# A change to a kernel

A Trainium2 kernel in Tile for eight cores. Each change is traced through the code before it is run; then its result is given, and at the end why.

## The inputs

From the reference program:

~~~python
kernel_name = 'mk_adj_ffn_d1_adj_r2_e0c368'
~~~

The reference program's inputs, by name, type and shape, before any split over the cores:

~~~text
x: bfloat16 [128, 64, 128]
adj: bfloat16 [64, 64]
L0_gnn_W1: bfloat16 [256, 128]
L0_gnn_b1: bfloat16 [256]
L0_gnn_g1: bfloat16 [256]
L0_gnn_be1: bfloat16 [256]
L0_gnn_W2: bfloat16 [128, 256]
L0_gnn_b2: bfloat16 [128]
L0_gnn_g2: bfloat16 [128]
L0_gnn_be2: bfloat16 [128]
L0_ffn_router_w: bfloat16 [8, 128]
L0_ffn_w1: bfloat16 [8, 341, 128]
L0_ffn_w2: bfloat16 [8, 128, 341]
L0_ffn_w3: bfloat16 [8, 341, 128]
~~~

## The kernel

This version passes the check below. Parts that the changes do not touch are left out, as marked.

~~~python
import concourse.bass as bass
import concourse.tile as tile
from concourse import mybir
from concourse.libnrt import PhysicalAddress, fabric_of
from concourse.replica_groups import get_dma_mask_from_physical, logical_to_physical_core_id
BF = mybir.dt.bfloat16
F32 = mybir.dt.float32
AF = mybir.ActivationFunctionType
ALU = mybir.AluOpType
AX = mybir.AxisListType
ET = mybir.EngineType
EPS = 1e-5
TOK = 1024
NT = 8
E, H, C = 8, 341, 128
T, Q = 11, 31
# ... lines 17 to 22 stand in the diff
    nc = tc.nc
    with (
        tc.sbuf_pool(name="const", bufs=1) as cp,
        tc.sbuf_pool(name="act", bufs=4) as wp,
        tc.psum_pool(name="ps", bufs=1) as pp,
        tc.manual_schedule(engines={ET.PE, ET.Activation, ET.DVE, ET.Pool, ET.SP}),
    ):
        body(tc, nc, ins, outs[0], cp, wp, pp)
def body(tc, nc, ins, out, cp, wp, pp):
    V, S, G, PE = nc.vector, nc.scalar, nc.gpsimd, nc.tensor
    group = [list(range(8))]
    def sb(shape, dt, name, pool=cp, **kw):
        return pool.tile(shape, dt, name=name, **kw)
    def psum(name, tag, dt):
        return pp.tile([128, 512 if dt is F32 else 1024], dt, name=name, tag=tag, bufs={"g": 6, "w": 1, "d": 1}[tag])
    def psg(name, dt=F32):
        return psum(name, "g", dt)
    def psw(name, dt=F32):
        return psum(name, "w", dt)
    def psd(name, dt=F32):
        return psum(name, "d", dt)
    x_tok = sb([128, NT, C], BF, "x_tok")
    adj = sb([128, 64], BF, "adj")
    xr = ins["x"].rearrange("b n c -> (b n) c").rearrange("(t p) c -> p t c", p=128)
    w1n = sb([128, 2, 128], BF, "w1n")
    w2n = sb([128, 256], BF, "w2n")
    rwn = sb([8, 128], BF, "rwn")
    bn = sb([128, 6], BF, "bn")
    nat = {nm: sb([KP, NG, T * C], BF, nm + "nat") for nm in ("w1", "w3")}
    nat["w2"] = sb([C, E, H], BF, "w2nat")
    for t in (0, 2):
        nc.sync.dma_start(out=x_tok[:, t:t + 2, :], in_=xr[:, t:t + 2, :])
    nc.sync.dma_start(out=w1n[:], in_=ins["L0_gnn_W1"].rearrange("(j p) c -> p j c", p=128))
    for t in (4, 6):
        nc.sync.dma_start(out=x_tok[:, t:t + 2, :], in_=xr[:, t:t + 2, :])
    nc.sync.dma_start(out=w2n[:], in_=ins["L0_gnn_W2"][:, :])
    nc.sync.dma_start(out=rwn[:], in_=ins["L0_ffn_router_w"][:, :])
    for nm in ("w1", "w3"):
        nc.sync.dma_start(
            out=nat[nm][:],
            in_=ins["L0_ffn_" + nm].rearrange("e h c -> (e h c)").rearrange("(g p f) -> p g f", g=NG, p=KP))
    rank = nc.sync.partition_id()
    epsc = sb([128, 1], F32, "epsc")
    V.memset(epsc[:], EPS)
    warm = sb([128, 1], F32, "warm")
    S.activation(warm[:], epsc[:], AF.Sqrt)
    ones_f = sb([128, 128], F32, "ones_f")
    id_f = sb([128, 128], F32, "id_f")
    id2 = sb([64, 2, 64], F32, "id2")
    a64 = sb([64, 2, 64], F32, "a64")
    mhalf = sb([128, 4], F32, "mhalf")
    V.memset(mhalf[:], -0.5)
    G.memset(ones_f[:], 1.0)
    G.affine_select(out=id_f[:], in_=ones_f[:], compare_op=ALU.is_equal, fill=0.0, base=0,
                    pattern=[[-1, 128]], channel_multiplier=1)
    G.dma_start(out=adj[:], in_=ins["adj"][:, :].unsqueeze(0).to_broadcast([2, 64, 64]))
    G.dma_start(out=bn[:, 0:2], in_=ins["L0_gnn_g1"].rearrange("(j p) -> p j", p=128))
    G.dma_start(out=bn[:, 2:4], in_=ins["L0_gnn_be1"].rearrange("(j p) -> p j", p=128))
    jmat = sb([128, 1], BF, "jmat")
    V.memset(jmat[:], 1.0 / C)
    ident = sb([128, 128], BF, "ident")
    V.tensor_copy(ident[:], id_f[:])
    offd = sb([128, 64], BF, "offd")
    for pb in (slice(0, 64), slice(64, 128)):
        V.tensor_scalar(offd[pb, :], id_f[pb, pb], -1.0, 1.0, ALU.mult, ALU.add)
    cmat = sb([128, 128], BF, "cmat")
    V.tensor_scalar(cmat[:], id_f[:], -1.0 / C, None, ALU.add)
    def keep_warm(ps, n):
        for _ in range(n):
            PE.matmul(ps[:, 0:128], lhsT=ident[:], rhs=ident[:], start=True, stop=True)
    idle0 = psw("idle0")
    keep_warm(idle0, 13)
    twice = lambda m: m.unsqueeze(1).to_broadcast([64, 2, 64])
    flat = lambda m: m.rearrange("p a b -> p (a b)")
    V.tensor_copy(id2[:], twice(id_f[0:64, 0:64]))
    dg = psg("dg")
    st = sb([128, NT, 6], F32, "st")
    mv = sb([128, NT, 2], F32, "mv")
    rstd = sb([128, NT], F32, "rstd")
    xTn = sb([128, 2, 512], BF, "xTn")
    w1T = sb([128, 256], BF, "w1T_gnn")
    w1c = sb([128, 256], BF, "w1c")
    w2T = sb([128, 264], BF, "w2T_gnn")
    gs = sb([128, NT, 256], BF, "gs")
# ... lines 107 to 116 left out
    def ln_sqrt(hf):
        sl = slice(4 * hf, 4 * hf + 4)
        S.activation(rstd[:, sl], mv[:, sl, 1], AF.Sqrt, bias=epsc[:, 0:1], scale=1.0)
    def ln_rec(hf):
        sl = slice(4 * hf, 4 * hf + 4)
        V.reciprocal(rstd[:, sl], rstd[:, sl])
    xT_ps = [psd("xT_ps0", BF), psg("xT_ps1", BF)]
    def x_trans(ts):
        for t in ts:
            PE.transpose(xT_ps[t // 4][:, t % 4 * 128:(t % 4 + 1) * 128], x_tok[:, t, :], ident[:])
    g_ps = {}
    def lin1(t):
        if t % 2 == 0:
            g_ps[t] = psg(f"g{t}")
        g = g_ps[t // 2 * 2][:, (t % 2) * 256:(t % 2) * 256 + 256]
        g_ps[t, 0] = g
        PE.matmul(g, lhsT=xTn[:, t // 4, (t % 4) * 128:(t % 4 + 1) * 128], rhs=w1c[:], start=True, stop=True)
    def lin1_out(t, eng):
        if eng is S:
            S.activation(gs[:, t, :], g_ps[t, 0], AF.Identity, scale=rstd[:, t:t + 1])
        else:
            eng.tensor_scalar(gs[:, t, :], g_ps[t, 0], rstd[:, t:t + 1], None, ALU.mult)
    x_trans(range(4))
    keep_warm(idle0, 1)
    wt_ps = psg("wt_ps", BF)
    for j in range(2):
        PE.transpose(wt_ps[:, j * 128:(j + 1) * 128], w1n[:, j, :], ident[:])
    keep_warm(idle0, 2)
    x_trans(range(4, 6))
    S.copy(xTn[:, 0, :], xT_ps[0][:, 0:512])
    for t in range(4):
        ln_stats(t)
    G.tensor_tensor(a64[:], twice(adj[0:64, :]), id2[:], ALU.add)
    for t in range(4):
        ln_aggr(t)
    ln_sqrt(0)
    V.scalar_tensor_tensor(junk[:], adj[:], 1.0, offd[:], ALU.mult, ALU.mult, accum_out=rsum[:])
    PE.matmul(dg[:, 0:1], lhsT=flat(a64[:]), rhs=ones_f[0:64, 0:1], start=True, stop=True)
    S.copy(w1T[:], wt_ps[:, 0:256])
    S.activation(dinv[:], dg[:, 0:1], AF.Sqrt, bias=rsum[:, 0:1], scale=1.0)
    ln_stats(4)
    ln_rec(0)
    for t in (5, 6):
        ln_stats(t)
    w1c_ps = psg("w1c_ps")
    PE.matmul(w1c_ps[:, 0:256], lhsT=cmat[:], rhs=w1T[:], start=True, stop=True)
    S.copy(w1c[:], w1c_ps[:, 0:256])
    x_trans(range(6, 8))
    keep_warm(psg("idle1"), 2)
    V.reciprocal(dinv[:], dinv[:])
    V.tensor_scalar(ahs[:, 1, :], a64[:, 0, :], dinv[0:64, 0:1], None, ALU.mult)
    ln_stats(7)
    for t in range(4, 8):
        ln_aggr(t)
    for t in range(4):
        lin1(t)
    ahT_ps = psw("ahT_ps")
    for b in range(2):
        PE.matmul(ahT_ps[:, 64 * b:64 * b + 64], lhsT=flat(ahs[:, 1 - b:3 - b, :]), rhs=id_f[0:64, 0:64],
                  start=True, stop=True)
    S.copy(xTn[:, 1, :], xT_ps[1][:, 0:512])
    lin1_out(0, S)
    lin1_out(1, S)
    lin1_out(2, V)
    lin1_out(3, V)
    ln_sqrt(1)
    S.activation(ahT[:], ahT_ps[:, 0:128], AF.Identity, scale=dinv[:, 0:1])
    S.dma_start(out=nat["w2"][:], in_=ins["L0_ffn_w2"].rearrange("e c h -> c e h"))
    ln_rec(1)
    for t in range(4, 8):
        lin1(t)
    for j in range(2):
        PE.transpose(wt_ps[:, 256 + j * 128:256 + (j + 1) * 128], w2n[:, j * 128:(j + 1) * 128], ident[:])
    PE.transpose(wt_ps[:, 512:520], rwn[:], ident[0:8, 0:8])
    for t in range(4, 8):
        lin1_out(t, S)
    S.copy(w2T[:], wt_ps[:, 256:520])
    h_ps = [[None, None], [None, None]]
    st1 = sb([128, 2, 2, 6], F32, "st1")
    for nh in range(2):
        for j in range(2):
            p = psg(f"h{j}{nh}")
            for t in range(4):
                PE.matmul(p[:, t * 128:(t + 1) * 128], lhsT=gs[:, 4 * nh + t, j * 128:(j + 1) * 128], rhs=ahT[:],
                          start=True, stop=True)
            V.bn_stats(st1[:, j, nh, :], p[:])
            h_ps[j][nh] = p
    G.dma_start(out=bn[:, 4:5], in_=ins["L0_gnn_g2"].rearrange("(j p) -> p j", p=128))
    G.dma_start(out=bn[:, 5:6], in_=ins["L0_gnn_be2"].rearrange("(j p) -> p j", p=128))
    xT = sb([128, 2, 512], BF, "xT")
    def reorder(eng, dst, src, **kw):
        d = dst.rearrange("c (a b p) -> c a p b", a=2, b=2)
        s = src.rearrange("c (a p b) -> c a p b", a=2, b=2)
        if kw:
# ... lines 211 to 229 stand in the diff
        with tc.collective(replica_groups=group, shared_outs=[rcv[:]], sems=1, stream=name) as cc:
            inc = cc.remote_dma_broadcast_einops(rcv[:], src, remote_sem=cc.sems[0], repeat="R p f -> S p R f")
            cc.wait_inc(cc.sems[0], inc, acquire=[rcv[:]])
        return rcv
    for hf in range(2):
        G.tensor_copy(xT[:, hf, :].rearrange("c (a b p) -> c a p b", a=2, b=2),
# ... lines 236 to 267 stand in the diff
    gm1 = sb([128, 2], F32, "gm1")
    bi1 = sb([128, 2], F32, "bi1")
    nbe1 = sb([128, 1], F32, "nbe1")
    V.tensor_scalar(nbe1[:], bnf[:, 3:4], -1.0, None, ALU.mult)
    for j in range(2):
        V.bn_aggr(mv1[:, j, :], r1[:, :, 12 * j:12 * j + 12])
    S.activation(sd1[:], mv1[:, :, 1], AF.Sqrt, bias=epsc[:, 0:1], scale=1.0)
    V.tensor_tensor(gm1[:], mv1[:, :, 0], bnf[:, 0:2], ALU.mult)
    V.scalar_tensor_tensor(bi1[:, 0:1], sd1[:, 0:1], bnf[:, 2:3], gm1[:, 0:1], ALU.mult, ALU.subtract)
    V.scalar_tensor_tensor(bi1[:, 1:2], sd1[:, 1:2], nbe1[:, 0:1], gm1[:, 1:2], ALU.mult, ALU.add)
    V.reciprocal(rs1[:], sd1[:])
# ... lines 279 to 285 stand in the diff
        S.activation(u[:, 0, sl], h_ps[0][nh][:], AF.Relu, bias=bi1[:, 0:1], scale=bnf[:, 0:1])
        V.tensor_scalar(u[:, 1, sl], h_ps[1][nh][:], bnf[:, 1:2], bi1[:, 1:2], ALU.mult, ALU.max)
    ob = sb([128, 2, 512], BF, "ob")
    st2 = sb([128, 2, 6], F32, "st2")
    mvl = sb([128, 2], F32, "mvl")
    nml = sb([128, 1], F32, "nml")
    o_ps = []
    for nh in range(2):
        p = psg(f"o{nh}")
        for j in range(2):
            PE.matmul(p[:], lhsT=w2s[:, j, :],
                      rhs=u[:, j, nh * 512:(nh + 1) * 512], start=(j == 0), stop=(j == 1))
        V.bn_stats(st2[:, nh, :], p[:])
# ... lines 299 to 323 stand in the diff
    s2 = sb([128, 1], F32, "s2")
    dmg = sb([128, 1], F32, "dmg")
# ... lines 326 to 334 stand in the diff
    V.scalar_tensor_tensor(dmg[:], mvl[:, 0:1], mv2[:, 0:1], bnf[:, 4:5], ALU.subtract, ALU.mult)
    V.reciprocal(rs2[:], sd2[:])
    V.scalar_tensor_tensor(t2b[:], dmg[:], rs2[:, 0:1], bnf[:, 5:6], ALU.mult, ALU.add)
    V.tensor_scalar(cms[:], cmg[:], rs2[:, 0:1], None, ALU.mult)
# ... lines 339 to 463 stand in the diff
    orow = out.rearrange("b n c -> (b n) c").rearrange("(r h a p b) c -> h a p r (b c)", r=8, h=2, a=2, b=2)
    def evac(hf, a0, a1):
        S.copy(yo[hf][:, a0 * 256:a1 * 256], y[hf][a0][:, 0:(a1 - a0) * 256])
    def send(cc, pieces):
        for arm in tc.SwitchCoreId([ET.Pool], n=128):
            r = arm.logical % 8
            dst = PhysicalAddress.from_phys(logical_to_physical_core_id(rank0(arm)))
            for k, hf, a0, a1 in pieces:
                cs = slice(a0 * 256, a1 * 256)
                g = gath[:, :, hf, cs]
                if r == 0:
                    if k == 0:
                        cc.wait_entry_barrier(synchronizes=[gath[:]])
                    cc.wait_inc(cc.sems[k], sum(
                        get_dma_mask_from_physical(logical_to_physical_core_id(arm.logical + q),
                                                   arm.pa.phys).bit_count() for q in range(1, 8)), acquire=[g])
                else:
                    cc.remote_dma(g[:, r, :], yo[hf][:, cs], remote_sem=cc.sems[k], pid=dst.pnc, routing_id=dst.rid,
                                  dma_engine_mask=get_dma_mask_from_physical(arm.pa.phys, dst.phys))
        pairs = [(hf, a, slice(a * 256, (a + 1) * 256)) for _, hf, a0, a1 in pieces for a in range(a0, a1)]
        with tc.If(rank == 0):
            for hf, a, ca in pairs:
# ... lines 486 to 593 stand in the diff
~~~

## The check

Each version is built for the chip and then run in the instruction-level simulator with its race detector on. The run must end, and the outputs must be finite and agree with the reference within bounds. A version can fail by a data race, a semaphore race, a deadlock, NaN or inf, wrong values, a read of memory that it has not written, or a refusal by the build. The simulator fills memory that was never written with NaN and refuses most reads of bytes that still belong to an earlier tile. Tile gives a tile its slot at its first write; tiles of one tag take their slots in the order in which the code first writes them, while other ready work may be reordered; a deadlock over slots is found when the kernel is built.

## Change 1, to the kernel above

~~~diff
--- before.py
+++ after.py
@@ -17,6 +17,8 @@
 NG = 2
 KP = 124
 NCH = NG * T
+HU = 114
+CAP = 64
 def input_shard_spec():
     return {"x": (("core_a", "core_b", "hbm"), None, None)}
 def kernel(tc, ins, outs):
@@ -211,19 +213,36 @@
             eng.activation(d, s, AF.Identity, **kw)
         else:
             eng.copy(d, s)
-    wT = {"w1": sb([128, NCH, KP], BF, "w1T"), "w3": sb([128, NCH, KP], BF, "w3T"), "w2": sb([KP, NCH, C], BF, "w2T")}
-    def wtrans(nm, j0, ps):
+    wT = {nm: sb([128, E, 3 * HU], BF, nm + "T") for nm in ("w1", "w3")}
+    w2p = sb([C, E, 3 * HU], BF, "w2p")
+    w2x = sb([HU, 3 * E, C], BF, "w2x")
+    for m in (wT["w1"], wT["w3"], w2p):
+        G.memset(m[:, :, H:], 0.0)
+    def wtrans(nm, j0):
+        ps = {0: psg, 16: psd, 8: psw}[j0](f"tp{nm}{j0}", BF)
         n = min(8, NCH - j0)
-        w, rows = (C, KP) if nm == "w2" else (KP, 128)
         for i in range(n):
             g, t = divmod(j0 + i, T)
-            if nm == "w2":
-                PE.transpose(ps[0:KP, i * w:(i + 1) * w], w2p[:, j0 + i, :, :].rearrange("c e q -> c (e q)"), ident[:])
-            else:
-                PE.transpose(ps[:, i * w:(i + 1) * w], nat[nm][:, g, t * C:(t + 1) * C], ident[0:KP, 0:KP])
-        def evac(eng, a=0, b=n):
-            d = wT[nm][:, j0 + a:j0 + b, :].rearrange("p a b -> p (a b)")
-            (S.copy if eng is S else V.tensor_copy)(d, ps[0:rows, a * w:b * w])
+            PE.transpose(ps[:, i * KP:(i + 1) * KP], nat[nm][:, g, t * C:(t + 1) * C], ident[0:KP, 0:KP])
+        def evac(eng):
+            for g in range(NG):
+                a, b = max(j0, g * T), min(j0 + n, g * T + T)
+                if a < b:
+                    d = wT[nm][:, 4 * g:4 * g + 4, (a - g * T) * Q:(b - g * T) * Q]
+                    (S.copy if eng is S else V.tensor_copy)(
+                        d.rearrange("c e (t q) -> c t e q", q=Q),
+                        ps[:, (a - j0) * KP:(b - j0) * KP].rearrange("c (t e q) -> c t e q", e=4, q=Q))
+        return evac
+    def w2_perm(e0, e1):
+        G.tensor_copy(w2p[:, e0:e1, 0:H].rearrange("c e (t q) -> c e t q", q=Q),
+                      nat["w2"][:, e0:e1, :].rearrange("c e (q t) -> c e t q", t=T))
+    def w2_trans(b, ps):
+        for i in range(8):
+            e, k = divmod(8 * b + i, 3)
+            PE.transpose(ps[0:HU, i * C:(i + 1) * C], w2p[:, e, k * HU:(k + 1) * HU], ident[:])
+        def evac(eng, a=0, z=8):
+            (S.copy if eng is S else V.tensor_copy)(
+                w2x[:, 8 * b + a:8 * b + z, :].rearrange("p a b -> p (a b)"), ps[0:HU, a * C:z * C])
         return evac
     def exchange(src, n, name):
         rcv = sb([128, 8, n], F32, name)
@@ -236,32 +255,33 @@
                       xTn[:, hf, :].rearrange("c (a p b) -> c a p b", a=2, b=2))
     rwc_ps = psw("rwc_ps")
     PE.matmul(rwc_ps[:, 0:8], lhsT=cmat[:], rhs=w2T[:, 256:264], start=True, stop=True)
-    rwf = sb([128, 8], F32, "rwf")
-    rwb = sb([128, 2, 8], BF, "rwb")
-    S.copy(rwf[:], rwc_ps[:, 0:8])
+    rwf = sb([128, 16], F32, "rwf")
+    rwb = sb([128, 2, 16], BF, "rwb")
+    S.copy(rwf[:, 0:8], rwc_ps[:, 0:8])
     r1 = exchange(st1[:].rearrange("p a b c -> p (a b c)"), 24, "bn1")
-    sel = sb([32, 32, Q], BF, "sel")
-    wtrans("w1", 0, psg("tp0", BF))(S)
-    ev = wtrans("w1", 16, psd("tp2", BF))
-    ev1 = wtrans("w1", 8, psw("tp1", BF))
+    G.tensor_copy(rwf[:, 8:16:2], rwf[:, 1:8:2])
+    G.tensor_copy(rwf[:, 9:16:2], rwf[:, 0:8:2])
+    wtrans("w1", 0)(S)
+    ev = wtrans("w1", 16)
+    ev1 = wtrans("w1", 8)
     ev1(S)
     ev(V)
-    ev3 = [wtrans("w3", 0, psd("tp3", BF)), wtrans("w3", 16, psg("tp5", BF)), wtrans("w3", 8, psw("tp4", BF))]
+    ev3 = [wtrans("w3", 0), wtrans("w3", 16), wtrans("w3", 8)]
     keep_warm(psg("idle3"), 8)
-    V.tensor_copy(rwb[:, 0, :], rwf[:])
     bnf = sb([128, 6], F32, "bnf")
     V.tensor_copy(bnf[:], bn[:])
+    V.tensor_copy(rwb[:, 0, :], rwf[:])
     V.tensor_tensor(rwb[:, 1, :], rwf[:], rwb[:, 0, :], ALU.subtract)
-    w2p = sb([C, NCH, 4, Q], BF, "w2p")
-    def w2_perm(j0, j1):
-        g, t0 = divmod(j0, T)
-        G.tensor_copy(w2p[:, j0:j1, :, :], nat["w2"][:, 4 * g:4 * g + 4, :]
-                      .rearrange("c e (q t) -> c t e q", t=T)[:, t0:t0 + j1 - j0, :, :])
     cmg = sb([128, 128], F32, "cmg")
-    rwg = sb([128, 8], F32, "rwg")
+    rwg = sb([128, 16], F32, "rwg")
     G.tensor_scalar(cmg[:], cmat[:], bnf[:, 4:5], 1.0, ALU.mult, ALU.mult)
     G.tensor_scalar(rwg[:], rwf[:], bnf[:, 4:5], 1.0, ALU.mult, ALU.mult)
-    w2_perm(0, 5)
+    upto = sb([128, 128], BF, "upto")
+    iot = sb([128, 2, CAP], BF, "iot")
+    G.affine_select(out=upto[:], in_=ones_f[:], compare_op=ALU.is_ge, fill=0.0, base=0,
+                    pattern=[[1, 128]], channel_multiplier=-1)
+    G.iota(iot[:], pattern=[[CAP, 2], [1, CAP]], base=1, channel_multiplier=0, allow_small_or_imprecise_dtypes=True)
+    w2_perm(0, 3)
     mv1 = sb([128, 2, 2], F32, "mv1")
     sd1 = sb([128, 2], F32, "sd1")
     rs1 = sb([128, 2], F32, "rs1")
@@ -279,7 +299,7 @@
     w2s = sb([128, 2, 128], BF, "w2s")
     for j in range(2):
         G.tensor_scalar(w2s[:, j, :], w2T[:, j * 128:(j + 1) * 128], rs1[:, j:j + 1], 1.0, ALU.mult, ALU.mult)
-    w2_perm(5, 11)
+    w2_perm(3, 5)
     u = sb([128, 2, TOK], BF, "u")
     for nh in range(2):
         sl = slice(nh * 512, (nh + 1) * 512)
@@ -299,25 +319,27 @@
         o_ps.append(p)
     r2 = exchange(st2[:].rearrange("p a b -> p (a b)"), 12, "bn2")
     ev3[2](S)
-    ev3[0](S)
-    xc = []
-    for hf in range(2):
-        p = psg(f"xc{hf}")
-        PE.matmul(p[:], lhsT=cmat[:], rhs=xT[:, hf, :], start=True, stop=False)
-        xc.append(p)
-    lg = psd("lg")
+    ev3[1](S)
+    xm = [psg("xm0"), psw("xm1")]
+    tile_of = lambda m, t: m[:, t // 4, (t % 4) * 128:(t % 4 + 1) * 128]
+    def centred(hf, src, w, start):
+        for i in range(4):
+            PE.matmul(xm[hf][:, i * 128:(i + 1) * 128], lhsT=tile_of(src, 4 * hf + i), rhs=w,
+                      start=start and i == 0, stop=False, skip_group_check=True)
     def logits(src, w, start):
         for i in range(8):
             for k in range(2):
-                PE.matmul(lg[:, i * 8:(i + 1) * 8], lhsT=src[:, i // 4, (i % 4) * 128:(i % 4 + 1) * 128],
-                          rhs=w[:, k, :], start=start and i == 0 and k == 0, stop=False, skip_group_check=True)
+                PE.matmul(lg[:, i * 8:(i + 1) * 8], lhsT=tile_of(src, i), rhs=w[:, k, i % 2 * 8:i % 2 * 8 + 8],
+                          start=start and i == 0 and k == 0, stop=False, skip_group_check=True)
+    for hf in range(2):
+        centred(hf, xT, cmat[:], True)
+    lg = psd("lg")
     logits(xT, rwb, True)
     V.bn_aggr(mvl[:], st2[:].rearrange("p a b -> p (a b)"))
     V.tensor_scalar(nml[:], mvl[:, 0:1], -1.0, None, ALU.mult)
     reorder(S, ob[:, 0, :], o_ps[0][:], bias=nml[:, 0:1], scale=1.0)
-    ev3[1](V)
-    w2_perm(11, 16)
-    w2_perm(16, 22)
+    ev3[0](V)
+    w2_perm(5, 6)
     mv2 = sb([128, 2], F32, "mv2")
     sd2 = sb([128, 1], F32, "sd2")
     rs2 = sb([128, 1], F32, "rs2")
@@ -326,9 +348,8 @@
     t2 = sb([128, 1], F32, "t2")
     t2b = sb([128, 1], BF, "t2b")
     cms = sb([128, 128], BF, "cms")
-    ct2 = sb([128, 1], F32, "ct2")
-    rsf = sb([128, 8], F32, "rsf")
-    rsb = sb([128, 2, 8], BF, "rsb")
+    rsf = sb([128, 16], F32, "rsf")
+    rsb = sb([128, 2, 16], BF, "rsb")
     V.bn_aggr(mv2[:], r2[:].rearrange("p a b -> p (a b)"))
     S.activation(sd2[:], mv2[:, 1:2], AF.Sqrt, bias=epsc[:, 0:1], scale=1.0)
     reorder(S, ob[:, 1, :], o_ps[1][:], bias=nml[:, 0:1], scale=1.0)
@@ -339,125 +360,166 @@
     G.tensor_scalar(rsf[:], rwg[:], rs2[:, 0:1], 1.0, ALU.mult, ALU.mult)
     G.tensor_copy(rsb[:, 0, :], rsf[:])
     G.tensor_tensor(rsb[:, 1, :], rsf[:], rsb[:, 0, :], ALU.subtract)
+    w2_perm(6, 8)
     V.scalar_tensor_tensor(t2[:], dmg[:], rs2[:, 0:1], bnf[:, 5:6], ALU.mult, ALU.add)
-    ct_ps = psg("ct_ps")
-    ev2 = wtrans("w2", 0, psg("tpw20", BF))
-    ev2b = wtrans("w2", 8, psw("tpw21", BF))
-    ev2(S, 4, 8)
+    V.tensor_tensor(s2[:], rs2[:], bnf[:, 4:5], ALU.mult)
     idle2 = psg("idle2")
-    PE.matmul(ct_ps[:, 0:1], lhsT=cmat[:], rhs=t2b[:], start=True, stop=True)
-    PE.matmul(xc[0][:], lhsT=cms[:], rhs=ob[:, 0, :], start=False, stop=True)
-    PE.matmul(xc[1][:], lhsT=cms[:], rhs=ob[:, 1, :], start=False, stop=True)
-    V.tensor_copy(ct2[:], ct_ps[:, 0:1])
-    V.tensor_tensor(s2[:], rs2[:], bnf[:, 4:5], ALU.mult)
-    ev2(V, 0, 4)
-    ev2b(V, 0, 4)
-    ev2b(V, 4, 8)
+    ev2 = [w2_trans(0, psg("tpw20", BF))]
+    t2row = t2b[:, 0:1].to_broadcast([128, 128])
+    def centred_t2(hf):
+        PE.matmul(xm[hf][:].rearrange("p (t c) -> p t c", t=4), lhsT=t2row,
+                  rhs=cmat[:].unsqueeze(1).to_broadcast([128, 4, 128]), start=False, stop=False, skip_group_check=True)
+    centred_t2(0)
+    centred(0, ob, cms[:], False)
     logits(ob, rsb, False)
-    PE.matmul(lg[:, 0:64].rearrange("p (t e) -> p t e", e=8), lhsT=t2b[:, 0:1].to_broadcast([128, 128]),
-              rhs=rwb[:, 0:1, :].to_broadcast([128, 8, 8]), start=False, stop=True, skip_group_check=True)
-    ev2c = wtrans("w2", 16, psw("tpw22", BF))
-    sq = [sb([128, 512], BF, f"sq{hf}") for hf in range(2)]
-    xcs = [sb([128, 512], F32, f"xcs{hf}") for hf in range(2)]
-    rs = sb([128, 4], F32, "rs")
+    PE.matmul(lg[:, 0:64].rearrange("p (t e) -> p t e", e=16), lhsT=t2row,
+              rhs=rwb[:, 0:1, :].to_broadcast([128, 4, 16]), start=False, stop=True, skip_group_check=True)
+    centred_t2(1)
+    centred(1, ob, cms[:], False)
+    ones_b = sb([128, 1], BF, "ones_b")
+    V.memset(ones_b[:], 1.0)
+    m8 = sb([128, 8, 8], F32, "m8")
+    mk = sb([128, 8, 8], BF, "mk")
+    posm = sb([128, 8, 8], BF, "posm")
+    flag = sb([1, 1], mybir.dt.int32, "flag")
+    lgv = lg[:, 0:64].rearrange("p (t e) -> p t e", e=8)
+    bc = lambda a: a.to_broadcast([128, 8, 8])
+    sqj = sb([128, 128], BF, "sqj")
+    ss = sb([128, 8], F32, "ss")
+    rs = sb([128, 8], F32, "rs")
     rr = sb([128, 8], F32, "rr")
-    rb = sb([128, 8], BF, "rb")
-    xhT = sb([128, 2, 512], BF, "xhT")
-    vr = [None, None]
-    rB = [None, None]
-    def ln2_var(hf):
-        vr[hf] = psg("vr0") if hf == 0 else psw("vr1")
+    xh = sb([128, NT, 128], BF, "xh")
+    zb = sb([128, 1], F32, "zb")
+    for hf in range(2):
         for t in range(4):
-            PE.matmul(vr[hf][:, t:t + 1], lhsT=sq[hf][:, t * 128:(t + 1) * 128], rhs=jmat[:], start=True, stop=True)
-    def ln2_bcast(hf):
-        rB[hf] = psg("rB0") if hf == 0 else psw("rB1")
-        for t in range(4):
-            PE.matmul(rB[hf][:, t * 128:(t + 1) * 128], lhsT=rb[:, 4 * hf + t:4 * hf + t + 1].to_broadcast([128, 128]),
-                      rhs=ident[:], start=True, stop=True)
-    def ln2_out(hf, c=slice(0, 512)):
-        V.tensor_tensor(xhT[:, hf, c], rB[hf][:, c], xcs[hf][:, c], ALU.mult)
-    dd, m8, d, th, den, ex, mk, em, em2 = ([sb([128, 4, 8], F32, f"{n}{h}") for h in range(2)]
-                                       for n in ("dd", "m8", "d", "th", "den", "ex", "mk", "em", "em2"))
-    gt = [sb([128, 4, 8], BF, f"gt{h}") for h in range(2)]
-    s12 = [sb([128, 4, 1], F32, f"s12{h}") for h in range(2)]
-    gtT = [sb([32, 128], BF, f"gtT{h}") for h in range(2)]
-    gB = sb([KP, 2, NG, 512], BF, "gB")
-    bc = lambda a: a.to_broadcast([128, 4, 8])
-    def gates_top(h):
-        for t in range(4):
-            V.max(m8[h][:, t, :], lg[:, 32 * h + 8 * t:32 * h + 8 * t + 8])
-    def gates_max(h):
-        l = lg[:, 32 * h:32 * h + 32].rearrange("p (t e) -> p t e", e=8)
-        V.tensor_tensor(dd[h][:], l, bc(m8[h][:, :, 0:1]), ALU.subtract)
-    def gates_mask(h):
-        l = lg[:, 32 * h:32 * h + 32].rearrange("p (t e) -> p t e", e=8)
-        V.tensor_tensor(mk[h][:], l, bc(m8[h][:, :, 1:2]), ALU.is_ge)
-    def gates_a(h):
-        V.tensor_tensor(d[h][:], dd[h][:], bc(rr[:, 4 * h:4 * h + 4].unsqueeze(2)), ALU.mult)
-        S.activation(th[h][:], d[h][:], AF.Tanh, bias=zb[:, 0:1], scale=0.5)
-    def gates_b(h):
-        V.tensor_scalar(den[h][:], th[h][:], -1.0, 1.0, ALU.mult, ALU.add)
-        V.reciprocal(den[h][:], den[h][:])
-        V.scalar_tensor_tensor(ex[h][:], th[h][:], 1.0, den[h][:], ALU.add, ALU.mult)
-        V.scalar_tensor_tensor(em2[h][:], mk[h][:], 1e-9, ex[h][:], ALU.add, ALU.mult)
-        V.tensor_tensor(em[h][:], ex[h][:], mk[h][:], ALU.mult)
-        V.tensor_reduce(s12[h][:, :, 0], em2[h][:], AX.X, ALU.add)
-        V.reciprocal(s12[h][:], s12[h][:])
-        V.tensor_tensor(gt[h][:], em[h][:], bc(s12[h][:]), ALU.mult)
-    def gates_t(h):
-        tp = psw(f"gtT_ps{h}", BF)
-        PE.transpose(tp[0:32, 0:128], gt[h][:].rearrange("p t e -> p (t e)"), ident[:])
-        V.tensor_copy(gtT[h][:], tp[0:32, 0:128])
-    def gates_c(h, g, eng):
-        gp = psg(f"gp{h}{g}")
-        for t in range(4):
-            k = t * 8 + 4 * g
-            PE.matmul(gp[0:KP, t * 128:(t + 1) * 128], lhsT=sel[:, k:k + 4, :].rearrange("p a b -> p (a b)"),
-                      rhs=gtT[h][:], start=True, stop=True)
-        (S.copy if eng is S else V.tensor_copy)(gB[:, h, g, :], gp[0:KP, :])
-        return gp
-    zb = sb([128, 1], F32, "zb")
-    vs = sb([128, 4], F32, "vs")
+            S.activation(sqj[:], xm[hf][:, t * 128:(t + 1) * 128], AF.Square, accum_out=ss[:, 4 * hf + t:4 * hf + t + 1])
+        S.activation(rs[:, 4 * hf:4 * hf + 4], ss[:, 4 * hf:4 * hf + 4], AF.Sqrt, bias=epsc[:, 0:1], scale=1.0 / C)
+    for t in range(8):
+        V.max(m8[:, t, :], lgv[:, t, :])
+    V.tensor_tensor(mk[:], lgv, bc(m8[:, :, 1:2]), ALU.is_ge)
+    V.reciprocal(rr[:, 0:4], rs[:, 0:4])
+    S.activation(zb[:], rs[:, 7:8], AF.Silu, scale=0.0)
+    keep_warm(idle2, 8)
+    pos = psg("pos")
+    PE.matmul(pos[:, 0:64], lhsT=upto[:], rhs=mk[:].rearrange("p t e -> p (t e)"), start=True, stop=True)
+    PE.matmul(pos[0:1, 64:128], lhsT=ones_b[:], rhs=mk[:].rearrange("p t e -> p (t e)"), start=True, stop=True)
+    V.tensor_tensor(posm[:], pos[:, 0:64].rearrange("p (t e) -> p t e", e=8), mk[:], ALU.mult)
+    def xhat(t, eng):
+        src = xm[t // 4][:, (t % 4) * 128:(t % 4 + 1) * 128]
+        if eng is S:
+            S.activation(xh[:, t, :], src, AF.Identity, scale=rr[:, t:t + 1])
+        else:
+            V.tensor_scalar(xh[:, t, :], src, rr[:, t:t + 1], None, ALU.mult)
+    oh = sb([128, NT, 8, CAP], BF, "oh")
+    xs = [sb([128, 4, 2, 4, CAP], BF, f"xs{h}") for h in range(2)]
+    def onehot(eng, t, rnd, dst):
+        eng.tensor_tensor(dst, iot[:, rnd:rnd + 1, :].to_broadcast([128, 8, CAP]),
+                          posm[:, t, :].unsqueeze(2).to_broadcast([128, 8, CAP]), ALU.is_equal)
+    def to_slots(t, m, dst, eng, nm):
+        p = psg(f"{nm}{t}")
+        PE.matmul(p[:], lhsT=xh[:, t, :], rhs=m.rearrange("p i k -> p (i k)"), start=True, stop=True)
+        for_s = dst[:, :, (t % 4) // 2, t % 2::2, :]
+        return lambda e=eng: (S.copy if e is S else V.tensor_copy)(
+            for_s, p[:].rearrange("c (a i k) -> c a i k", a=4, i=2))
+    dd, th, den, ex, em, em2 = (sb([128, 8, 8], F32, n) for n in ("dd", "th", "den", "ex", "em", "em2"))
+    gt = sb([128, 8, 8], BF, "gt")
+    s12 = sb([128, 8, 1], F32, "s12")
+    def gates_a():
+        V.tensor_tensor(dd[:], lgv, bc(m8[:, :, 0:1]), ALU.subtract)
+    def gates_b():
+        V.tensor_tensor(dd[:], dd[:], bc(rr[:].unsqueeze(2)), ALU.mult)
+        S.activation(th[:], dd[:], AF.Tanh, bias=zb[:, 0:1], scale=0.5)
+    def gates_c():
+        V.tensor_scalar(den[:], th[:], -1.0, 1.0, ALU.mult, ALU.add)
+        V.reciprocal(den[:], den[:])
+        V.scalar_tensor_tensor(ex[:], th[:], 1.0, den[:], ALU.add, ALU.mult)
+        V.scalar_tensor_tensor(em2[:], mk[:], 1e-9, ex[:], ALU.add, ALU.mult)
+        V.tensor_tensor(em[:], ex[:], mk[:], ALU.mult)
+        V.tensor_reduce(s12[:, :, 0], em2[:], AX.X, ALU.add)
+        V.reciprocal(s12[:], s12[:])
+        V.tensor_tensor(gt[:], em[:], bc(s12[:]), ALU.mult)
+    def gated(eng, t, dst, m):
+        eng.tensor_tensor(dst, m, gt[:, t, :].unsqueeze(2).to_broadcast([128, 8, CAP]), ALU.mult)
+    ohT = sb([128, NT, 4, 128], BF, "ohT")
+    def from_slots(t0, ms, dst, eng, nm):
+        p = psg(f"{nm}{t0}", BF)
+        for i, m in enumerate(ms):
+            for a in range(4):
+                PE.transpose(p[:, (4 * i + a) * 128:(4 * i + a + 1) * 128],
+                             m[:, 2 * a:2 * a + 2, :].rearrange("p i k -> p (i k)"), ident[:])
+        (S.copy if eng is S else V.tensor_copy)(dst.rearrange("p t a k -> p (t a k)"), p[:])
     x1T = sb([128, 2, 512], BF, "x1T")
     def resid(hf):
         G.tensor_scalar(x1T[:, hf, :], ob[:, hf, :], s2[:, 0:1], t2[:, 0:1], ALU.mult, ALU.add)
         G.tensor_tensor(x1T[:, hf, :], x1T[:, hf, :], xT[:, hf, :], ALU.add)
+    def up(src, n, nm):
+        p1 = psg(f"p1_{nm}_{n}")
+        p3 = psg(f"p3_{nm}_{n}")
+        for p, w in ((p1, "w1"), (p3, "w3")):
+            for i in range(2):
+                e, k = divmod(2 * n + i, 3)
+                x = src[:, e // 2, :, 1:3, :] if e % 2 else src[:, e // 2, :, 0:4:3, :]
+                PE.matmul(p[0:HU, i * 256:(i + 1) * 256].rearrange("p (s x k) -> p s x k", s=2, x=2),
+                          lhsT=wT[w][:, e, k * HU:(k + 1) * HU], rhs=x, start=True, stop=True)
+        s = sb([HU, 512], BF, "s", wp, bufs=6)
+        h = sb([HU, 512], BF, "h", wp, bufs=8)
+        def act():
+            S.activation(s[:], p1[0:HU, :], AF.Silu)
+        def fin():
+            V.tensor_tensor(h[:], p3[0:HU, :], s[:], ALU.mult)
+        return h, act, fin
+    def down(yb, h, n):
+        for i in range(2):
+            e, k = divmod(2 * n + i, 3)
+            for s in range(2):
+                o = (e % 2 * 2 + s) * 128
+                PE.matmul(yb[:, o:o + 128], lhsT=h[:, i * 256 + s * 128:i * 256 + (s + 1) * 128],
+                          rhs=w2x[:, 2 * n + i, :], start=(e % 2 == 0 and k == 0 and s == 0),
+                          stop=(k == 2), skip_group_check=True)
+    Y = [sb([128, 4, 2, 2, 128], BF, f"Y{h}") for h in range(2)]
+    def y_out(dst, a, yb):
+        S.copy(dst[0:64, a].rearrange("p x s c -> p (x s c)"), yb[0:64, :])
+        for x in range(2):
+            V.tensor_copy(dst[64:128, a, x].rearrange("p s c -> p (s c)"), yb[64:128, (1 - x) * 256:(2 - x) * 256])
+    def combine(bank, o, t, src, eps_, first, last):
+        for a in eps_:
+            PE.matmul(bank[:, o:o + 128], lhsT=ohT[:, t, a, :], rhs=src[:, a, t % 2, (t % 4) // 2, :],
+                      start=first and a == eps_[0], stop=False, skip_group_check=True)
+        if last:
+            PE.matmul(bank[:, o:o + 128], lhsT=tile_of(x1T, t), rhs=ident[:], start=False, stop=True,
+                      skip_group_check=True)
+    def overflow():
+        ohT2 = sb([128, 4, 4, 128], BF, "ohT2")
+        xs2 = sb([128, 4, 2, 4, CAP], BF, "xs2")
+        Y2 = sb([128, 4, 2, 2, 128], BF, "Y2")
+        for hf in range(2):
+            for t0 in (0, 2):
+                ms = []
+                for t in (4 * hf + t0, 4 * hf + t0 + 1):
+                    m = sb([128, 8, CAP], BF, "oh2", wp, bufs=2)
+                    onehot(V, t, RND2, m[:])
+                    to_slots(t, m[:], xs2, S, "e")()
+                    gated(V, t, m[:], m[:])
+                    ms.append(m)
+                from_slots(4 * hf + t0, ms, ohT2[:, t0:t0 + 2], S, "f")
+            for a in range(4):
+                hs = []
+                for n in range(3 * a, 3 * a + 3):
+                    h, act, fin = up(xs2, n, f"x{hf}")
+                    act()
+                    fin()
+                    hs.append((h, n))
+                yb = psg(f"z{hf}{a}")
+                for h, n in hs:
+                    down(yb, h, n)
+                y_out(Y2, a, yb)
+            cp_ = psg(f"cor{hf}")
+            for t in range(4):
+                for a in range(4):
+                    PE.matmul(cp_[:, t * 128:(t + 1) * 128], lhsT=Y2[:, a, t % 2, t // 2, :], rhs=ohT2[:, t, a, :],
+                              start=(t == 0 and a == 0), stop=(a == 3), skip_group_check=True)
+            V.tensor_tensor(x1T[:, hf, :], x1T[:, hf, :], cp_[:], ALU.add)
     y = {}
-    vv, hg = {}, {}
-    seq = [(hf, j) for hf in range(2) for j in range(NCH)]
-    NB = 14
-    def up(hf, j, copy):
-        p1 = psg(f"p1_{hf}_{j}")
-        p3 = psg(f"p3_{hf}_{j}")
-        for c in (slice(0, 256), slice(256, 512)) if (hf, j) == (0, 0) else (slice(0, 512),):
-            PE.matmul(p1[0:KP, c], lhsT=wT["w1"][:, j, :], rhs=xhT[:, hf, c], start=True, stop=True)
-            PE.matmul(p3[0:KP, c], lhsT=wT["w3"][:, j, :], rhs=xhT[:, hf, c], start=True, stop=True)
-        s = sb([KP, 512], BF, "s", wp, bufs=6)
-        h3 = sb([KP, 512], BF, "h3", wp, bufs=6) if copy else p3
-        v = sb([KP, 512], BF, "v", wp, bufs=NB)
-        def act():
-            S.activation(s[:], p1[0:KP, :], AF.Silu)
-            if copy:
-                S.copy(h3[:], p3[0:KP, :])
-        def fin(c=slice(0, 512)):
-            V.tensor_tensor(v[:, c], h3[0:KP, c], s[:, c], ALU.mult)
-            vv[hf, j] = v
-        return act, fin
-    def gate(i, c=slice(0, 512)):
-        hf, j = seq[i]
-        if c.start == 0:
-            hg[hf, j] = sb([KP, 512], BF, "hgt", wp, bufs=NCH + 4)
-        eng = V if i % 5 in (1, 3) or i == 0 or i >= 2 * NCH - 3 else G
-        eng.tensor_tensor(hg[hf, j][:, c], gB[:, hf, j // T, c], vv[hf, j][:, c], ALU.mult)
-    ybank = lambda hf, t: (y[hf][t // 2 if hf else 0], (t % 2 if hf else t) * 128)
-    def down(hf, j, t):
-        b, o = ybank(hf, t)
-        PE.matmul(b[:, o:o + 128], lhsT=hg[hf, j][:, t * 128:(t + 1) * 128], rhs=wT["w2"][:, j, :],
-                  start=(j == 0 and o == 0), stop=False, skip_group_check=True)
-    def down_x(hf, t):
-        b, o = ybank(hf, t)
-        PE.matmul(b[:, o:o + 128], lhsT=x1T[:, hf, t * 128:(t + 1) * 128], rhs=ident[:],
-                  start=False, stop=True, skip_group_check=True)
     yo = [sb([128, 512], BF, f"yo{hf}") for hf in range(2)]
     gath = sb([128, 8, 2, 512], BF, "gath")
     rank0 = lambda arm: arm.logical - arm.logical % 8
@@ -486,108 +548,91 @@
                 nc.sync.dma_start(out=orow[hf, a][:, 0:1, :], in_=yo[hf][:, ca].unsqueeze(1))
             for hf, a, ca in pairs:
                 nc.sync.dma_start(out=orow[hf, a][:, 1:8, :], in_=gath[:, 1:8, hf, ca])
+    ND = 12
+    RND1, RND2 = 0, 1
     def moe(cc):
-        done, fin_prev = 0, None
-        down_n = [0, 0]
-        def downs(i, lag, a):
-            if i - lag < down_n[a]:
-                return
-            h, k = seq[down_n[a]]
-            down_n[a] += 1
-            if k == 0 and h == 0 and a == 0:
-                y[0] = [psd("y0")]
-            if k == 0 and h == 1 and a == 0:
-                y[1] = [psw("y1a"), psd("y1b")]
-            for t in (2 * a, 2 * a + 1):
-                down(h, k, t)
-        for i, (hf, j) in enumerate(seq):
-            copy = i in (0, 2, 4) or (5 < i < 18 and i % 2 == 0) or (i >= 18 and i % 3 == 0)
-            act, fin = up(hf, j, copy)
-            if i == 3:
-                gates_t(0)
+        hs, fin_prev = {}, None
+        yb = {}
+        def downs(n):
+            hf, k = divmod(n, ND)
+            a = k // 3
+            if k % 3 == 0:
+                yb[hf, a] = (psd, psw)[a % 2](f"y{hf}{a}")
+            down(yb[hf, a], hs.pop(n), k)
+            if k % 3 == 2:
+                y_out(Y[hf], a, yb[hf, a])
+        def spread(n):
+            if n == 0:
+                ev2[0](V, 0, 4)
+                ev2[0](S, 4, 8)
+                gates_a()
+                V.reciprocal(rr[:, 4:8], rs[:, 4:8])
+                V.tensor_reduce(flag[:], pos[0:1, 64:128], AX.X, ALU.max)
+            if n == 1:
+                ev2.append(w2_trans(1, psg("tpw21", BF)))
+                ev2[1](S, 0, 4)
+                ev2[1](V, 4, 8)
+                gates_b()
+            if n == 2:
+                gates_c()
+                for t in range(4, 8):
+                    xhat(t, S if t % 2 else V)
+            if n in (3, 4, 5, 6):
+                onehot(V, n + 1, RND1, oh[:, n + 1])
+            if n == 3:
+                for t in range(4):
+                    gated(V if t in (1, 3) else G, t, oh_g[:, t], oh[:, t])
+                resid(0)
+                resid(1)
+            if n == 8:
+                for t in range(4, 8):
+                    gated(G, t, oh_g[:, t], oh[:, t])
+            if n == 4:
+                ev2.append(w2_trans(2, psg("tpw22", BF)))
+                ev2[2](S, 0, 4)
+                ev2[2](V, 4, 8)
+            if n in (5, 6, 7, 8):
+                to_slots(n - 1, oh[:, n - 1], xs[1], S if n % 2 else V, "d")()
+            if n in (9, 10, 16, 17):
+                t0 = {9: 0, 10: 2, 16: 4, 17: 6}[n]
+                from_slots(t0, [oh_g[:, t0], oh_g[:, t0 + 1]], ohT[:, t0:t0 + 2], S if n % 2 else V, "t")
+            if n == 11:
+                fv = nc.values_load(flag[0:1, 0:1], engines=[ET.PE, ET.Activation, ET.DVE, ET.Pool, ET.SP],
+                                    min_val=0, max_val=128,
+                                    skip_runtime_bounds_check_because="the number of a 128-token tile's tokens")
+                with tc.If(fv > OVER):
+                    overflow()
+            if n == 15:
+                y[0] = [psg("yt0")]
+                for t in range(4):
+                    combine(y[0][0], t * 128, t, Y[0], range(4), t == 0, True)
+                evac(0, 0, 2)
+                send(cc, [(0, 0, 0, 2)])
+        for n in range(2 * ND):
+            hf, k = divmod(n, ND)
+            h, act, fin = up(xs[hf], k, str(hf))
+            hs[n] = h
+            spread(n)
             act()
-            if i == 4:
-                gates_c(0, 0, S)
-            if i == 0:
-                ln2_var(1)
-                gates_b(0)
-                V.tensor_scalar(vs[:], vr[1][:, 0:4], EPS, None, ALU.add)
-                G.tensor_tensor(rr[:, 4:8], vs[:], mhalf[:], ALU.pow)
-                G.tensor_copy(rb[:, 4:8], rr[:, 4:8])
-                resid(1)
-            if i == 2 * NCH - 1:
-                gate(done)
-                done += 1
-            if fin_prev:
-                fin_prev()
-            fin_prev = fin
-            if i == 4:
-                gates_top(1)
-                gates_max(1)
-                gates_mask(1)
-                gate(0)
-                done = 1
-            if i == 5:
-                gates_a(1)
-            if i == 7:
-                gates_c(0, 1, S)
-                ln2_bcast(1)
-            if i == 8:
-                ln2_out(1)
-            if i == 10:
-                gates_b(1)
-            if i == 16:
-                gates_t(1)
-            if i in (18, 19):
-                gates_c(1, i - 18, S)
-            while i >= 4 and done < min(i - 1, 2 * i - 5):
-                gate(done)
-                done += 1
-            if i >= 5:
-                lag = min(8, 5 + (i - 5) // 3)
-                downs(i, lag, 0)
-                downs(i, lag if i < NCH + 8 else NCH, 1)
-                if i == NCH + 7:
-                    for t in range(4):
-                        down_x(0, t)
-                    evac(0, 0, 2)
-                    send(cc, [(0, 0, 0, 2)])
-        for c in (slice(0, 256), slice(256, 512)):
-            fin_prev(c)
-            for i in range(done, 2 * NCH):
-                gate(i, c)
-        while down_n[0] < 2 * NCH:
-            downs(99, 0, 0)
-            if down_n[0] < 2 * NCH:
-                downs(99, 0, 1)
+            fin()
+            if n >= 2:
+                downs(n - 2)
+        downs(2 * ND - 2)
+        downs(2 * ND - 1)
+        y[1] = [psg("yt1a"), psg("yt1b")]
         for a in range(2):
-            while down_n[a] < 2 * NCH:
-                downs(99, 0, a)
-            down_x(1, 2 * a)
-            down_x(1, 2 * a + 1)
+            for t in (4 + 2 * a, 5 + 2 * a):
+                combine(y[1][a], t % 2 * 128, t, Y[1], range(4), t % 2 == 0, True)
             evac(1, a, a + 1)
         send(cc, [(1, 1, 0, 1), (2, 1, 1, 2)])
-    S.activation(sq[0][:], xc[0][:], AF.Square, bias=ct2[:, 0:1], scale=1.0)
-    S.activation(xcs[1][:], xc[1][:], AF.Identity, bias=ct2[:, 0:1], scale=1.0)
-    V.tensor_scalar(xcs[0][:], xc[0][:], ct2[:, 0:1], None, ALU.add)
-    gates_top(0)
-    ln2_var(0)
-    S.activation(rs[:], vr[0][:, 0:4], AF.Sqrt, bias=epsc[:, 0:1], scale=1.0)
-    S.activation(zb[:], rs[:, 3:4], AF.Silu, scale=0.0)
-    with nc.allow_low_precision("scale of a bf16 activation"):
-        V.reciprocal(rb[:, 0:4], rs[:])
-    keep_warm(idle2, 8)
-    ln2_bcast(0)
-    keep_warm(idle2, 8)
-    V.reciprocal(rr[:, 0:4], rs[:])
-    gates_max(0)
-    gates_a(0)
-    for c in (slice(0, 256), slice(256, 512)):
-        ln2_out(0, c)
-    ev2c(V)
-    gates_mask(0)
-    G.tensor_tensor(sq[1][:], xcs[1][:], xcs[1][:], ALU.mult)
-    G.tensor_copy(sel[:], id_f[0:32, 0:32].unsqueeze(2).to_broadcast([32, 32, Q]))
-    resid(0)
+    OVER = CAP
+    oh_g = sb([128, NT, 8, CAP], BF, "oh_g")
+    for t in range(4):
+        xhat(t, S)
+    for t in range(4):
+        onehot(V, t, RND1, oh[:, t])
+    evs = [to_slots(t, oh[:, t], xs[0], S if t < 2 else V, "d") for t in range(4)]
+    for ev in evs:
+        ev()
     with tc.collective(replica_groups=group, shared_outs=[gath[:]], sems=3, stream="out") as cc:
         moe(cc)
~~~

### Trace

1. Hunks in order.
   - Constants `HU=114`, `CAP=64`.
   - `wT` becomes [128,8,342], with new `w2p`, `w2x` and pad memsets; `wtrans` picks its own PSUM tag.
   - `rwf`/`rwb`/`rwg` widen to 16; `upto` and `iot` are new.
   - `xc` gives way to token-major `xm` (one "g", one "w"); `lg` stays on "d".
   - The gate block is rewritten with `m8`, `mk`, `pos`, `posm`, `flag`.
   - Dispatch (`oh`, `xs`), experts (`up`, `down`, `Y`), `combine`, `overflow` under `tc.If`, and a new `moe` loop of 24 trips.

2. Weight layout. `nat` partition is (e q), 4×31=124, with h = q*11+t. `wtrans` writes column t*31+q of expert e. Block j0=8 splits into j 8..10 (g=0) and 11..15 (g=1); j0=16 has n=6, all g=1. Bank use is 8*124=992 of 1024 bf16. `w2_perm` uses "(q t) -> t q", the same column order. Could column 341 stay unwritten? `G.memset(m[:, :, H:], 0.0)` covers all three tensors, so row 113 of chunk k=2 is Silu(0)*0.

3. `w2_trans(b)` writes index 8b+i, with e,k = divmod(8b+i,3). b=0 touches experts 0..2, which `w2_perm(0, 3)` filled; b=2 touches up to 7, filled by `w2_perm(6, 8)`. `down` at n reads index 2n+i: n=0 reads 0,1 on trip 2, n=3 reads 6,7 on trip 5, n=8 reads 16,17 on trip 10. Evacuations sit in trips 0, 1 and 4, so each precedes its reader.

4. Router columns. `rwf[:, 8:16:2]` takes 1,3,5,7 and `9:16:2` takes 0,2,4,6, so odd tiles hold swapped pairs. `logits` selects `i % 2 * 8`; the t2 matmul repeats 16 columns four times, giving the same alternation over 64.

5. Slots of experts. `to_slots` sends tile t to s=(t%4)//2, x=t%2::2. Even t: expert 2a at x0, 2a+1 at x2. Odd t: 2a+1 at x1, 2a at x3. `up` reads `0:4:3` for even e (x0,x3) and `1:3` for odd e (x1,x2). Correct experts.

6. Back again. In `yb`, partitions 0:64 of even e are the even tile, 64:128 the odd tile; for odd e the reverse. `y_out` copies 0:64 straight and 64:128 with `(1 - x) * 256`. So `Y[:, a, 0]` is the even tile with expert 2a low and 2a+1 high; `Y[:, a, 1]` is the odd tile with 2a+1 low. `ohT` transposes columns 2a,2a+1, which in odd tiles are 2a+1,2a. They match.

7. Accumulation bits. `centred` starts only at i==0; the Trainium skill's PSUM page says a start clears bits over the whole bank, so i=1..3 overwrite, and later t2 and `ob` passes add. `down` starts at e%2==0,k==0,s==0 only; the other three column ranges find clear bits. `combine` starts once per bank and ends with the x1T matmul. `xm` never gets `stop=True`; the same page says that last flag has no observable effect, and the matmuls carry `skip_group_check=True`.

8. `pos`: the second start=True matmul clears the bits of quadrant 0 after the first group is finished. Only bits are cleared, data stays, and nothing later accumulates there. `upto` keeps j>=p, so pos is an inclusive count; `iot` starts at 1, so unselected zeros match nothing. Counts to 128 are exact in bf16.

9. "g" slots, six. Through r1: four h tiles, tpw30, idle3 make six, tpw10 being copied at once. o0 can take idle3's slot. Later: xm0, tpw20, idle2, pos, then d0..d3. Is d3 stuck? tpw20 and pos are held until `spread(0)`, which leaves the other four for d0..d3. xm0's last readers are `xhat(t, S)`, t 0..3, issued before; idle2's last write is `keep_warm(idle2, 8)`, also before. Exactly six.

10. That sum holds only if any free slot may be taken. Under strict rotation d3 would land on tpw20 and hang. In the passing code `wt_ps` is written first, then xT_ps1, dg, w1c_ps, idle1, g0, and g2 is a seventh while `wt_ps` still awaits its later transposes; strict rotation would have hung there. Slots therefore come from those free.

11. "w" and "d". xm1 follows tpw38 (`ev3[2](S)`), lg follows tpw316 (`ev3[1](S)`). y00 on "d" is first written on trip 2, after `gates_a` on trip 0 read lg last. y01 on "w" comes on trip 5, after `xhat` 4..7 on trip 2. Each later y follows the `y_out` two pairs back.

12. Trip order. `oh[4..7]` are written on trips 3..6, dispatched on 5..8, `xs[1]` first read on trip 12. `gt` comes on trip 2, `oh_g[0..3]` on 3, `ohT[0..3]` on 9 and 10. `downs(11)` on trip 13 finishes `Y[0]`, and combine is on trip 15. `ohT[4..7]` come on 16 and 17, before the tail. `rr[:, 4:8]` on trip 0 precedes `gates_b` and `xhat` 4..7. `resid` on trip 3 precedes the overflow's update of `x1T`.

13. Overflow under `tc.If` on trip 11: p1 and p3 of n=11 hold two "g" slots; inside, at most p1, p3 or one z/e/f/cor tile are added. "h" holds n=9, n=10 plus three, below 8. "oh2" has two slots for two tiles. With RND2, iot holds 65..128, completing the tokens missed.

14. Operands. GpSimd's new work touches only SBUF. VectorE's PSUM readers (`mk`, `posm`, `h`, `dd` among them) have one PSUM input each. Two-SBUF-input operations start at partition 0. `flag` is an int32 max of PSUM counts; exact. Whether the builder objects to an int32 reduce output, or to a branch on all engines within the collective, no printed line shows. SBUF's largest tensor is gath with 16 KiB; the tensors stay far below 208 KiB.

15. Forecast: no fault stands. The riskiest new access is d3's slot among six, closed by `xhat(t, S)` and `keep_warm(idle2, 8)` before it; the builder-side treatment of `values_load` and the mid-loop branch remains the residual risk. A pass is expected.

Verdict before the run: it passes the check (chance of passing: 75 in 100).

### Result

The version deadlocked.

~~~text
concourse.bass_interp.DeadlockException: Deadlock detected!
Tile e0_876 (needed by I-870, BassTileConditionalBlock from kernel.py::603) is waiting for a slot of tag 'g' of pool 'ps' (bufs=6); only 2 of that tag's slots are held (by p1_0_11_855, p3_0_11_856), but this control-flow block can't start until as many are free as its body uses.
If the tiles on a line above must be live at the same time, raise bufs= for their tag or give some of them another tag.
Core 0, ins I-1366, InstActivation from kernel.py::467 deadlocked waiting for instruction I-1330, InstActivation from kernel.py::467 to start in instruction I-1366
Core 0, ins I-1366, InstActivation from kernel.py::467 deadlocked waiting for instruction I-870, BassTileConditionalBlock from kernel.py::603 to start in instruction I-1366
Core 0, ins I-1367, InstTensorTensor from kernel.py::469 deadlocked waiting for instruction I-1366, InstActivation from kernel.py::467 to complete in instruction I-1367
Core 0, ins I-1367, InstTensorTensor from kernel.py::469 deadlocked waiting for instruction I-870, BassTileConditionalBlock from kernel.py::603 to start in instruction I-1367
Core 0, ins I-1367, InstTensorTensor from kernel.py::469 deadlocked waiting for instruction I-1331, InstTensorTensor from kernel.py::469 to start in instruction I-1367
Core 0, ins I-1369, InstMatmult from kernel.py::476 deadlocked waiting for instruction I-870, BassTileConditionalBlock from kernel.py::603 to start in instruction I-1369
Core 0, ins I-1370, InstMatmult from kernel.py::476 deadlocked waiting for instruction I-1369, InstMatmult from kernel.py::476 to start in instruction I-1370
Core 0, ins I-1371, InstMatmult from kernel.py::476 deadlocked waiting for instruction I-1370, InstMatmult from kernel.py::476 to start in instruction I-1371
Core 0, ins I-1372, InstMatmult from kernel.py::476 deadl
~~~

## Trying a fix

The message says block I-870, which needs `e0` on "g", waits although only `p1_0_11` and `p3_0_11` hold slots of the six. A block starts only when as many slots are free as its body uses; four free are too few. The change calls `up` for n=11 before `spread(11)`, which opens the `tc.If`; `act()` and `fin()`, the last readers of both tiles, follow the block, as the later lines show, the last one cut. Step 13 counted the body's live tiles instead. PSUM's eight banks are taken (6+1+1), so with the body's tiles kept on "g" the block must move before `up`, where every earlier "g" tile has been read. The same slip likely stands on "h": h9 and h10 stay held for `down`, while the body writes 24 such tiles over eight slots, so its "h" tiles need their own tag.

~~~diff
--- before.py
+++ after.py
@@ -453,5 +453,5 @@
         G.tensor_scalar(x1T[:, hf, :], ob[:, hf, :], s2[:, 0:1], t2[:, 0:1], ALU.mult, ALU.add)
         G.tensor_tensor(x1T[:, hf, :], x1T[:, hf, :], xT[:, hf, :], ALU.add)
-    def up(src, n, nm):
+    def up(src, n, nm, hname="h"):
         p1 = psg(f"p1_{nm}_{n}")
         p3 = psg(f"p3_{nm}_{n}")
@@ -463,5 +463,5 @@
                           lhsT=wT[w][:, e, k * HU:(k + 1) * HU], rhs=x, start=True, stop=True)
         s = sb([HU, 512], BF, "s", wp, bufs=6)
-        h = sb([HU, 512], BF, "h", wp, bufs=8)
+        h = sb([HU, 512], BF, hname, wp, bufs=8)
         def act():
             S.activation(s[:], p1[0:HU, :], AF.Silu)
@@ -506,5 +506,5 @@
                 hs = []
                 for n in range(3 * a, 3 * a + 3):
-                    h, act, fin = up(xs2, n, f"x{hf}")
+                    h, act, fin = up(xs2, n, f"x{hf}", "hx")
                     act()
                     fin()
@@ -597,10 +597,4 @@
                 t0 = {9: 0, 10: 2, 16: 4, 17: 6}[n]
                 from_slots(t0, [oh_g[:, t0], oh_g[:, t0 + 1]], ohT[:, t0:t0 + 2], S if n % 2 else V, "t")
-            if n == 11:
-                fv = nc.values_load(flag[0:1, 0:1], engines=[ET.PE, ET.Activation, ET.DVE, ET.Pool, ET.SP],
-                                    min_val=0, max_val=128,
-                                    skip_runtime_bounds_check_because="the number of a 128-token tile's tokens")
-                with tc.If(fv > OVER):
-                    overflow()
             if n == 15:
                 y[0] = [psg("yt0")]
@@ -611,4 +605,10 @@
         for n in range(2 * ND):
             hf, k = divmod(n, ND)
+            if n == 11:
+                fv = nc.values_load(flag[0:1, 0:1], engines=[ET.PE, ET.Activation, ET.DVE, ET.Pool, ET.SP],
+                                    min_val=0, max_val=128,
+                                    skip_runtime_bounds_check_because="the number of a 128-token tile's tokens")
+                with tc.If(fv > OVER):
+                    overflow()
             h, act, fin = up(xs[hf], k, str(hf))
             hs[n] = h
~~~

Before `up` of n=11, `act` and `fin` of n=10 and both `from_slots` copies have read their banks, so all six "g" slots and all six "s" slots can come free. The "hx" tag leaves h9 and h10 alone and costs 8 KiB a partition, against an estimated 150 KiB of 208. `flag`, `x1T` and `gt` are still written earlier. The branch itself has not yet been simulated, so a hidden fault there remains the main risk. Chance of passing: 70 in 100.

The patched version passed the check.

The run confirms that the deadlock is gone; it does not show that the "hx" tag was needed, nor whether `fv > OVER` ever held, and the patched version was not run on a chip. The patch cures the fault for the check. "the block must move before `up`" is too strong: after `fin()` in trip 11 both tiles are also read. It gives up issuing trip 11's `up` matmuls ahead of the block, and 8 KiB a partition.

## Why change 1 failed

The message itself states the deciding rule: a control-flow block starts only when as many slots of a tag are free as its body uses. All 70 PSUM tiles of `overflow()`, 35 per half, come through `psg`. Before the change, no control-flow block in the printed trip loop used tag "g": the only blocks there are those of `send`, which take no PSUM tile.

On a chip. The build stops while the instructions are being ordered, so no program exists and nothing reaches a chip.

The trace in hindsight. Step 13 went wrong. It reached the right place: "p1 and p3 of n=11 hold two "g" slots; inside, at most p1, p3 or one z/e/f/cor tile are added." It assumed that slots inside a block are taken one by one as they free up, so that peak liveness plus two was the test. It did not check how a block that is scheduled as one unit obtains its slots.

The same step's "`h` holds n=9, n=10 plus three, below 8" uses the same count. Whether tag "h" would have stalled next is not known: the patched version gave the body its own tag in the same run that moved the block.

Step 14's open question, whether the builder objects to a branch on all engines within the collective, was a different one; the patched version keeps that branch and passes. Step 15's "no fault stands" carried the error of step 13 on, and named d3's slot as the riskiest access in place of the block's slots.

To carry over. When a conditional block is inserted between a tile's write and its last read, check whether its body uses that tile's tag. As many slots of the tag as the block's body uses must be free before it starts, and where `tc.manual_schedule` orders their engines, tiles whose readers are written after it cannot be released first.
